# A change to a kernel

A Trainium2 kernel in raw Bass. Each change is traced through the code before it is run; then its result is given, and at the end why.

## The inputs

From the reference program:

~~~python
kernel_name = 'mk_prb_d1_jaxref_r8_591e25'
~~~

The reference program's inputs, by name, type and shape:

~~~text
L0_attn_x: float32 [8, 256, 128]
L0_attn_WQ: float32 [16, 8, 128]
L0_attn_WK: float32 [16, 8, 128]
L0_attn_WV: float32 [16, 8, 128]
L0_attn_WO: float32 [128, 128]
L0_attn_gamma: float32 [128]
L0_attn_beta: float32 [128]
L0_ffn_expert_tokens: float32 [8, 128]
L0_ffn_W1: float32 [8, 128, 512]
L0_ffn_b1: float32 [8, 512]
L0_ffn_W2: float32 [8, 512, 512]
L0_ffn_b2: float32 [8, 512]
L0_ffn_W3: float32 [8, 512, 128]
L0_ffn_b3: float32 [8, 128]
~~~

## The kernel

This version passes the check below. Parts that the changes do not touch are left out, as marked.

~~~python
import numpy as np
import concourse.bass as bass
from concourse import mybir
F32 = mybir.dt.float32
F32R = mybir.dt.float32r
BF16 = mybir.dt.bfloat16
I32 = mybir.dt.int32
U32 = mybir.dt.uint32
ALU = mybir.AluOpType
ACT = mybir.ActivationFunctionType
AX = mybir.AxisListType
NTOK, D, HID, NEXP = 2048, 128, 512, 8
NTT = NTOK // 128
NB, SEQ, NHEAD = 8, 256, 16
NT = 39
NTP = 40
LATE = 3
C_ID, C_MASK, C_BLK, C_CEN = 0, 128, 256, 384
C_TAB = 512
C_P = 1536
C_IT = 1537
C_K = 1577
C_L = 1593
C_G = 1657
C_REP = 1661
C_N = 2173
B_IO, B_TRI, B_ONE, B_LM = 0, 128, 256, 384
B_N = 448
# ... lines 29 to 60 left out
class Queue:
    def __init__(self, sem):
        self.sem, self.n, self.ops = sem, 0, []
    def __call__(self, fn, *needs, sig=True):
        self.ops.append((fn, [x for x in needs if x is not None], sig))
        if sig:
            self.n += 1
            return (self.sem, self.n)
    def dma(self, fn, done, *needs):
        self.ops.append((fn, [x for x in needs if x is not None], done.sem))
        done.n += 16
        return (done.sem, done.n)
    def emit(self, eng):
        seen = {}
        for fn, needs, sig in self.ops:
            for sem, value in (x for n in needs for x in (n if isinstance(n, list) else [n])):
                if seen.get(sem.name, 0) < value:
                    eng.wait_ge(sem, value)
                    seen[sem.name] = value
            ins = fn()
            if sig is True:
                ins.then_inc(self.sem, 1)
            elif sig is not False:
                ins.then_inc(sig, 16)
class DmaSem:
    def __init__(self, sem):
        self.sem, self.n = sem, 0
def moe_retention_kernel(nc, x, wqkv, wvo, gb, etokT, w1, w2, w3, b1t, b23, cf, cb, out):
    def at(name, cols, dt, off, parts=128):
        return nc.alloc_sbuf_tensor_at(name, [parts, cols], dt, offset=off)
    R0 = 16512
    W2H, W2L = R0, R0 + 65536
    W1O, W3O = R0 + 131072, R0 + 147456
# ... lines 94 to 100 left out
    b3s = at("b3s", 8 * 128, F32, B3O)
    o = F0
    ident = at("ident", 128, F32, o); o += 512
# ... lines 104 to 107 left out
    b1s = at("b1s", 32, F32, o); o += 128
# ... lines 109 to 120 left out
    o = G0
    cs = at("cs", 384, F32, o); o += 1536
    small = at("small", C_REP - C_P, F32, o); o += 512
    cbs = at("cbs", B_N, BF16, o); o += 896
    wq = at("wq", 512, F32, o); o += 2048
    et = at("et", 8, F32, o); o += 32
    mv = at("mv", 32, F32, o); o += 128
    st = at("st", 96, F32, o); o += 384
    vs = at("vs", 128, F32, o); o += 512
    qr = [at("qr0", 256, F32, o), at("qr1", 256, F32, o + 1024)]; o += 2048
    kr = [at("kr0", 256, F32, o), at("kr1", 256, F32, o + 1024)]; o += 2048
    qh = at("qh", 256, F32R, o); o += 1024
    rstd = at("rstd", 16, F32, o); o += 96
    wv = at("wv", 256, F32, o); o += 1024
    gbt = at("gbt", 2, F32, o); o += 32
    xr = [at(f"xr{i}", 256, F32, o + 1024 * i) for i in range(2)]; o += 2048
    rt = at("rt", 256, F32, o); o += 1024
    sq = at("sq", 256, F32, o); o += 1024
    rn = at("rn", 256, F32, o); o += 1024
    ob = at("ob", 256, F32, o); o += 1024
    vr = at("vr", 32, F32, o); o += 128
    eps = at("eps", 1, F32, o); o += 32
    assert o <= 229368, o
    A0 = W2H + 40960
    B0 = W2L + 40960
    C0, D0, E0 = W3O + 10240, B2O, W1O + 10240
    o = A0
    oh = [at(f"oh{i}", 128, BF16, o + 256 * i) for i in range(8)]; o += 2048
    bt = at("bt", 16 * NTP, BF16, o); o += 1280
    s1 = at("s1", 128, F32, A0)
    cm = at("cm", 128, F32, A0 + 512)
    sc = at("sc", 128, F32, A0 + 1024)
    s0 = at("s0", 128, F32, A0 + 1536)
    msk = at("msk", 128, BF16, A0 + 2048)
    ne = at("ne", 8, F32, A0 + 2304)
    ce = at("ce", 8, F32, A0 + 2336)
    be = at("be", 8, F32, A0 + 2368)
    dst = at("dst", 32, F32, A0 + 2400)
    dsi = at("dsi", 32, I32, A0 + 2528)
    dhi = at("dhi", 32, I32, A0 + 2656)
    dlo = at("dlo", 32, I32, A0 + 2784)
    dtf = at("dtf", 32, F32, o); o += 128
    dpf = at("dpf", 32, F32, o); o += 128
    tbh = at("tbh", 2 * NTP, F32, o); o += 320
    tbg = at("tbg", NTP, F32, o); o += 160
    tbe = at("tbe", NTP, F32, o - 480 - 256)
    assert o <= A0 + 4096
    xnt = at("xnt", 2048, F32, A0 + 4096)
    pt = [at(f"pt{i}", 512, F32, A0 + 12288 + 2048 * i) for i in range(6)]
    qx = at("qx", 4096, F32R, B0)
    xn = at("xn", 2048, F32, B0)
    kst = [at(f"kst{i}", 1024, F32R, B0 + 16384 + 4096 * i) for i in range(2)]
    gt = at("gt", 1024, BF16, B0 + 20480)
    eq = at("eq", 1024, BF16, B0 + 22528)
    vm = [at(f"vm{i}", 640, F32, C0 + 2560 * i) for i in range(2)]
    kt = at("kt", 128, F32, C0 + 5120)
    smt = at("smt", 128, F32, C0 + 5632)
    tab = at("tab", 1024, F32, D0)
    tmp = at("tmp", 512, F32, E0)
    repf = at("repf", 512, F32, A0 + 12288 + 10240)
    repm = at("repm", 2048, F32R, D0 + 4096)
    ql = at("ql", 256, F32R, E0 + 2048)
    kh = at("kh", 256, F32R, E0 + 4096)
    kl = at("kl", 256, F32R, E0 + 5120)
    ps = [nc.alloc_psum_tensor(f"ps{i}", [128, 512], F32) for i in range(8)]
    xnd = nc.dram_tensor("xnd", (NTOK, D), F32, kind="Internal").ap()
    cmask, cblk, ccen = (cs[:, 128 * i:128 * i + 128] for i in range(3))
    pcol = small[:, C_P - C_P:C_P - C_P + 1]
    iot = small[:, C_IT - C_P:C_IT - C_P + NTP]
    grp = lambda g: small[:, C_G - C_P + g:C_G - C_P + g + 1]
    k128 = small[:, C_K - C_P:C_K - C_P + 16]
    lm8 = small[:, C_L - C_P:C_L - C_P + 64]
    b_io, b_tri, b_one = (cbs[:, 128 * i:128 * i + 128] for i in range(3))
    b_lm = cbs[:, B_LM:B_LM + 64]
    S = lambda name: nc.alloc_semaphore(name)
    pe, act, dve, pool, sp = (Queue(S(f"q_{n}")) for n in ("pe", "act", "dve", "pool", "sp"))
    d_const, d_x, d_xn = DmaSem(S("d_const")), DmaSem(S("d_x")), DmaSem(S("d_xn"))
    d_bias, d_w1, d_w3, d_b2 = DmaSem(S("d_bias")), DmaSem(S("d_w1")), DmaSem(S("d_w3")), DmaSem(S("d_b2"))
    d_xr = [DmaSem(S(f"d_xr{i}")) for i in range(2)]
    d_stg = [DmaSem(S(f"d_stg{i}")) for i in range(4)]
    d_g = [DmaSem(S(f"d_g{i}")) for i in range(4)]
    d_s = DmaSem(S("d_s"))
    V, A, G, T = nc.vector, nc.scalar, nc.gpsimd, nc.tensor
    r3 = lambda ap, a, b: ap.rearrange("p (a b) -> p a b", a=a, b=b)
    xt = x.rearrange("(t p) d -> p t d", p=128)
    xv = xn[:].rearrange("p (t d) -> p t d", d=128)
    d_x4 = [DmaSem(S(f"d_x{i}")) for i in range(4)]
    e_x = []
    for i in range(4):
        e_x.append(sp.dma(lambda i=i: nc.sync.dma_start(xv[:, 4 * i:4 * i + 4, :], xt[:, 4 * i:4 * i + 4, :]), d_x4[i]))
    for dst_, src_ in ((ident[:], cf[:, 0:128]), (cs[:], cf[:, 128:512]), (small[:], cf[:, C_P:C_REP]),
                       (tmp[:, 0:B_N], cb), (et[:], etokT), (wq[:], wqkv), (wv[:], wvo), (gbt[:], gb),
                       (tab[:], cf[:, C_TAB:C_TAB + 1024]), (repf[:], cf[:, C_REP:C_N])):
        e_c = act.dma(lambda a=dst_, b=src_: nc.scalar.dma_start(a, b), d_const)
    for c in range(2):
        e_vz = pool(lambda c=c: G.memset(vm[c][:], 0.0))
    act.dma(lambda: nc.scalar.dma_start(b1s[:], b1t), d_bias)
    e_b = act.dma(lambda: nc.scalar.dma_start(b3s[:], b23[:, 4096:5120].partition_broadcast(128)), d_bias)
    def load1(es, *needs):
        return act.dma(lambda: nc.scalar.dma_start(w1s[:].rearrange("p (e k) -> p e k", e=8)[:, es],
                                                   w1[es].rearrange("e p k -> p e k")), d_w1, *needs)
    def load3(es, *needs):
        return act.dma(lambda: nc.scalar.dma_start(
            w3s[:].rearrange("p (e c k) -> p e c k", e=8, c=4)[:, es].rearrange("p e c k -> p (e c) k"),
            w3[es].rearrange("e (c p) k -> p (e c) k", p=128)), d_w3, *needs)
    load1(slice(0, 8 - LATE))
    load3(slice(0, 8 - LATE))
    w2src = w2.rearrange("e (c p) k -> e c p k", p=128)
    pieces = []
    for e in range(8):
        for c in range(4):
            pieces.append((w2src[e, c], w2h[:, e * 2048 + c * 512:][:, 0:512], w2l[:, e * 2048 + c * 512:][:, 0:512]))
    last_lo = [None] * 4
    staged = [0]
    highs, lows = {}, {}
    EARLY = 4 * (8 - LATE)
    RING = EARLY + 4
    d_raw = [DmaSem(S(f"d_raw{i}")) for i in range(4)]
    def load(i):
        loaded.append(sp.dma(lambda: nc.sync.dma_start(stg[i % 4][:], pieces[i][0]), d_stg[i % 4], last_lo[i % 4]))
    def high_part(i, *needs, on=None):
        src, hi, lo = pieces[i]
        raw = stg[i % 4][:] if i < RING else lo.bitcast(F32)
        eng, copy = on or (act, A.copy)
        highs[i] = eng(lambda: copy(hi, raw), loaded[i], *needs)
    def low_part(i, *needs, on=None):
        src, hi, lo = pieces[i]
        raw = stg[i % 4][:] if i < RING else lo.bitcast(F32)
        eng, sub = on or (dve, V.tensor_tensor)
        lows[i] = eng(lambda: sub(lo, raw, hi, ALU.subtract), highs[i], *needs)
        if i < RING:
            last_lo[i % 4] = lows[i]
    def stage():
        i = staged[0]
        staged[0] += 1
        high_part(i)
        low_part(i, on=(pool, G.tensor_tensor))
        if i + 4 < RING:
            load(i + 4)
    def load_raw(*needs):
        for j in range(4):
            e, c = divmod(RING + 2 * j, 4)
            dst = w2l[:, e * 2048 + c * 512:][:, 0:1024].bitcast(F32)
            loaded.extend(2 * [sp.dma(lambda e=e, c=c, dst=dst: nc.sync.dma_start(
                r3(dst, 2, 512), w2src[e, c:c + 2].rearrange("c p k -> p c k")), d_raw[j], *needs)])
    loaded = []
    for i in range(4):
        load(i)
    e_eps = dve(lambda: V.memset(eps[:], 1e-5))
    for t in range(16):
        e = dve(lambda t=t: V.bn_stats(st[:, 6 * t:6 * t + 6], xn[:, 128 * t:128 * t + 128]), e_x[t // 4])
    for t in range(16):
        e = dve(lambda t=t: V.bn_aggr(mv[:, 2 * t:2 * t + 2], st[:, 6 * t:6 * t + 6]), e)
    mvv = mv[:].rearrange("p (t k) -> p t k", k=2)
    e = act(lambda: A.activation(rstd[:], mvv[:, :, 1], ACT.Sqrt, bias=eps[:]), e)
    e = dve(lambda: V.reciprocal(rstd[:], rstd[:]), e)
    e_xn = []
    for t in range(16):
        e_xn.append(dve(lambda t=t: V.tensor_scalar(xn[:, 128 * t:128 * t + 128], xn[:, 128 * t:128 * t + 128],
                                                  mv[:, 2 * t:2 * t + 1], rstd[:, t:t + 1], ALU.subtract, ALU.mult), e))
    e_cb = dve(lambda: V.tensor_copy(cbs[:], tmp[:, 0:B_N]), e_c)
    e_st = sp.dma(lambda: nc.sync.dma_start(xnd.rearrange("(t p) d -> p t d", p=128), xv), d_xn, e_xn[15])
    psd = ps[6][:, 256:392]
    e_xt = []
    for g in range(5):
        for t in range(4 * g, 4 * g + 4 if g < 4 else 0):
            e = e_tr = pe(lambda t=t, g=g: T.transpose(ps[g][:, 128 * (t % 4):128 * (t % 4) + 128],
                                                xn[:, 128 * t:128 * t + 128], ident[:]), e_xn[t], e_c)
        if g < 4:
            e_xt.append(act(lambda g=g: A.copy(xnt[:, 512 * g:512 * g + 512], ps[g][:]), e))
        for t in range(4 * g - 4 if g else 0, 4 * g):
            e_sc = pe(lambda t=t: T.matmul(psd[:, 8 * t:8 * t + 8], xnt[:, 128 * t:128 * t + 128], et[:],
                                           start=True, stop=True, skip_group_check=True), e_xt[g - 1])
    for g in range(4):
        e_rep = pool(lambda g=g: G.tensor_scalar(r3(repm[:], 4, 512)[:, :, 128 * g:128 * g + 128], r3(repf[:], 4, 128),
                                                 grp(g), None, ALU.mult), e_c)
    e_qz = pool(lambda: G.memset(qx[:].bitcast(F32), 0.0), e_st, e_tr)
    e_b3 = pool(lambda: G.tensor_scalar(b3s[:], b3s[:], 0.5, None, ALU.mult), e_b)
    state = {}
    def dispatch():
        def step(fn, *needs):
            state["e"] = dve(fn, state.get("e"), *needs)
        scv = r3(sc[:], 16, 8)
        s_oth = scv.unsqueeze(2).to_broadcast([128, 16, 8, 8])
        s_own = scv.unsqueeze(3).to_broadcast([128, 16, 8, 8])
        four = lambda a: a.rearrange("p (t e f) -> p t e f", t=16, e=8)
        step(lambda: V.tensor_copy(sc[:], psd[:, 0:128]), e_sc, e_st)
        step(lambda: V.tensor_tensor(four(gt[:]), s_oth, s_own, ALU.is_gt))
        yield
        step(lambda: V.tensor_tensor(four(eq[:]), s_oth, s_own, ALU.is_equal))
        yield
        step(lambda: V.tensor_tensor(r3(eq[:], 16, 64), r3(eq[:], 16, 64),
                                     b_lm.unsqueeze(1).to_broadcast([128, 16, 64]), ALU.mult), e_cb)
        step(lambda: V.tensor_tensor(gt[:], gt[:], eq[:], ALU.add))
        yield
        step(lambda: V.tensor_reduce(s0[:], r3(gt[:], 128, 8), AX.X, ALU.add))
        R["gt"] = state["e"]
        step(lambda: V.tensor_scalar(msk[:], s0[:], 2.0, None, ALU.is_lt))
        e_m = state["e"]
        mv3 = r3(msk[:], 16, 8)
        pe(lambda: T.matmul(psd[:, 0:128], b_tri, msk[:], start=True, stop=False, skip_group_check=True), e_m, sig=False)
        for t in range(16):
            e_p = pe(lambda t=t: T.matmul(
                r3(psd[:, 8 * (t + 1):136], 16 - t, 8), b_one,
                mv3[:, t:t + 1, :].to_broadcast([128, 16 - t, 8]), start=False, stop=(t == 15), skip_group_check=True))
        yield
        step(lambda: V.tensor_copy(ne[:], psd[:, 128:136]), e_p)
        step(lambda: V.tensor_tensor(r3(cm[:], 8, 16), ne[:].unsqueeze(2).to_broadcast([128, 8, 16]),
                                     k128.unsqueeze(1).to_broadcast([128, 8, 16]), ALU.is_gt))
        step(lambda: V.tensor_reduce(ce[:], r3(cm[:], 8, 16), AX.X, ALU.add))
        step(lambda: V.tensor_tensor(r3(cm[:, 0:64], 8, 8), ce[:].unsqueeze(1).to_broadcast([128, 8, 8]),
                                     r3(lm8, 8, 8), ALU.mult))
        step(lambda: V.tensor_reduce(be[:], r3(cm[:, 0:64], 8, 8), AX.X, ALU.add))
        step(lambda: V.scalar_tensor_tensor(r3(s0[:], 16, 8), be[:].unsqueeze(1).to_broadcast([128, 16, 8]), 128.0,
                                            r3(psd[:, 0:128], 16, 8), ALU.mult, ALU.add))
        R["psd"] = state["e"]
        yield
        step(lambda: V.scalar_tensor_tensor(s1[:], s0[:], 1.0, msk[:], ALU.add, ALU.mult))
        step(lambda: V.tensor_reduce(dst[:, 0:16], r3(s1[:], 16, 8), AX.X, ALU.max))
        step(lambda: V.tensor_scalar(dst[:, 0:16], dst[:, 0:16], -1.0, None, ALU.add))
        step(lambda: V.scalar_tensor_tensor(s1[:], s0[:], -8192.0, msk[:], ALU.add, ALU.mult))
        step(lambda: V.tensor_reduce(dst[:, 16:32], r3(s1[:], 16, 8), AX.X, ALU.min))
        step(lambda: V.tensor_scalar(dst[:, 16:32], dst[:, 16:32], 8192.0, None, ALU.add))
        step(lambda: V.tensor_copy(dsi[:], dst[:]))
        step(lambda: V.tensor_scalar(dhi[:], dsi[:], 7, None, ALU.logical_shift_right))
        step(lambda: V.tensor_scalar(dlo[:], dsi[:], 127, None, ALU.bitwise_and))
        step(lambda: V.tensor_copy(dtf[:], dhi[:]))
        step(lambda: V.tensor_copy(dpf[:], dlo[:]))
        step(lambda: V.memset(ex[:], 0.0))
        for e_ in range(1, 8):
            step(lambda e_=e_: V.scalar_tensor_tensor(ex[:], iot, be[:, e_:e_ + 1], ex[:], ALU.is_ge, ALU.add))
        step(lambda: V.tensor_copy(exi[:], ex[:]))
        yield
        e0, used = state["e"], None
        bt3 = bt[:].rearrange("p (i k c) -> p i k c", i=8, k=2)
        for j in range(4):
            i8 = slice(8 * j, 8 * j + 8)
            for i in range(8 * j + 4, 8 * j + 8):
                e_oh = pool(lambda i=i: G.tensor_scalar(oh[i % 8][:], b_io, dpf[:, i:i + 1], None, ALU.is_equal),
                            used, e0)
            yield
            t1 = iot[:, 8 * (j % 2) + 1:8 * (j % 2) + 9]
            e = dve(lambda i8=i8: V.tensor_tensor(bt3[:, :, 1, :], iot.unsqueeze(1).to_broadcast([128, 8, NTP]),
                                                  dtf[:, i8].unsqueeze(2).to_broadcast([128, 8, NTP]), ALU.is_equal),
                    e0, used)
            dve(lambda t1=t1: V.tensor_tensor(bt3[:, :, 0, :], bt3[:, :, 1, :],
                                              t1.unsqueeze(2).to_broadcast([128, 8, NTP]), ALU.mult), e)
            e = dve(lambda: V.tensor_scalar(bt3[:, :, 1, :], bt3[:, :, 1, :], pcol, None, ALU.mult), e)
            for i in range(8 * j, 8 * j + 4):
                e = dve(lambda i=i: V.tensor_scalar(oh[i % 8][:], b_io, dpf[:, i:i + 1], None, ALU.is_equal), used)
# ... lines 371 to 376 left out
                R["psd"] = dve(lambda: V.tensor_copy(tbh[:], psd[:, 0:2 * NTP]), used)
            else:
                R["psd"] = dve(lambda: V.tensor_tensor(tbh[:], tbh[:], psd[:, 0:2 * NTP], ALU.add), used, R["psd"])
# ... lines 380 to 386 left out
        step(lambda: V.tensor_copy(sidx[:], tbe[:]))
        yield
    disp = dispatch()
    ov = out.rearrange("(b c p) d -> b p c d", p=128, c=2)
    xrv = x.rearrange("(b c p) d -> b p c d", p=128, c=2)
    mm = lambda o_, l, r, s=True, p=True: T.matmul(o_, l, r, start=s, stop=p, skip_group_check=True)
    R = {}
    d_ob = DmaSem(S("d_ob"))
    tabv = {0: tab[:, 0:512], 1: tab[:, 512:1024]}
    def proj(b, n):
        xs = xnt[:, 256 * b:256 * b + 256]
        for k in range(2):
            R["proj", n, b] = pe(lambda k=k: mm(ps[n][:, 256 * k:256 * k + 256], wq[:, 256 * n + 128 * k:256 * n + 128 * k + 128], xs),
                   R.get(("qx", 0, b - 1)) if n == 0 else R.get(("kst", 0, b - 1)), e_xt[b // 2], e_c)
    def rotate(b, n):
        dstb = (qr, kr)[n][b % 2]
        hi, lo = ((qh, ql), (kh, kl))[n]
        e = dve(lambda: V.tensor_tensor(tmp[:], ps[n][:], tabv[n], ALU.mult), R["proj", n, b], e_cb, R.get("tmp"))
        R["tmp"] = R["rot", n, b] = dve(lambda: V.tensor_tensor(dstb[:], tmp[:, 0:256], tmp[:, 256:512], ALU.add), e,
                                        R.get(("cross", b - 2)), R.get(("kt", b - 2)))
        e = act(lambda: A.copy(hi[:], dstb[:]), R["tmp"], R.get(("rep", n, b - 1)))
        R["lo", n, b] = pool(lambda: G.tensor_tensor(lo[:], dstb[:], hi[:], ALU.subtract), e, R.get(("rep", n, b - 1)))
    def stack(b, n):
        hi, lo = ((qh, ql), (kh, kl))[n]
        bank = ((ps[0], ps[5]), (ps[1], ps[0]))[n]
        free = (R["kst", 1, b], R.get(("qx", 1, b - 1))) if n == 0 else (R["rot", 1, b], R["rot", 0, b])
        for g in range(4):
            cols = slice(256 * (g // 2), 256 * (g // 2) + 256)
            for k, (src, s_) in enumerate(((hi, True), (lo, False))):
                w = repm[:, 1024 * n + 512 * k + 128 * g:1024 * n + 512 * k + 128 * g + 128]
                e = pe(lambda g=g, src=src, s_=s_, w=w, cols=cols: mm(bank[g % 2][:, cols], w, src[:], s_, not s_),
                       R["lo", n, b], free[g % 2], e_rep)
            R["rep", n, g, b] = R["rep", n, b] = e
    def unstack_k(b):
        for i, bank, eng, copy in ((0, ps[1], act, A.copy), (1, ps[0], dve, V.tensor_copy)):
            R["kst", i, b] = eng(lambda i=i, bank=bank, copy=copy: copy(
                kst[b % 2][:].rearrange("p (j i c) -> p j i c", j=2, i=2)[:, :, i, :], r3(bank[:], 2, 256)),
                                 R["rep", 1, 2 + i, b], R.get(("sc", b - 2)), R.get("gt"))
    def unstack_q(b, i):
        qv = qx[:].rearrange("p (j i m c) -> p j i m c", j=2, i=2, m=4)
        R["qx", i, b] = []
        for eng, copy, ms in ((act, A.copy, (0, 1)), (dve, V.tensor_copy, (2, 3))):
            for m in ms:
                rows = slice(32 * m, 32 * m + 32)
                e = eng(lambda m=m, rows=rows, copy=copy: copy(
                    qv[rows, :, i, m, :], r3(ps[(0, 5)[i]][rows, :], 2, 256)),
                    R["rep", 0, 2 + i, b], R.get(("sc", b - 1)), e_qz)
            R["qx", i, b].append(e)
    def projv(b):
        for c in range(2):
            R["v", b] = pe(lambda c=c: mm(ps[2][:, 128 * c:128 * c + 128],
                                          xnt[:, 256 * b + 128 * c:256 * b + 128 * c + 128], wv[:, 0:128]),
                           R.get(("smt", b - 1)), R.get(("vm", b - 1)))
    def unpackv(b):
        for c in range(2):
            R["vm", b] = act(lambda c=c: A.copy(
                vm[c][:].rearrange("p (g m u) -> p g m u", g=4, m=4)[:, :, :, 0:8],
                ps[2][:, 128 * c:128 * c + 128].rearrange("p (g m u) -> p g m u", g=4, m=4)),
                R["v", b], R.get(("av", b - 1)), e_vz)
        R["vs", b] = act(lambda: A.copy(vs[:], ps[2][:, 0:128]), R["v", b], R.get(("s", b - 1)))
    def ktrans(b):
        e = pe(lambda: T.transpose(ps[2][:, 256:384], kr[b % 2][:, 0:128], ident[:]), R["rot", 1, b], R["vs", b])
        R["kt", b] = act(lambda: A.copy(kt[:], ps[2][:, 256:384]), e, R.get(("s", b - 1)))
    def smat(b):
        R["s", b] = pe(lambda: mm(ps[2][:, 384:512], kt[:], vs[:]), R["kt", b])
        R["smt", b] = dve(lambda: V.tensor_tensor(smt[:], ps[2][:, 384:512], cblk, ALU.mult), R["s", b],
                          R.get(("cross", b - 1)))
    def score(b, i):
        c, g = divmod(i, 4)
        n = 8 * b + i
        bank, p = 3 + n % 2, pt[n % 6]
        qv = qx[:].rearrange("p (g m c i) -> p g m c i", g=4, m=4, c=2)
        R["sc", b] = pe(lambda: mm(r3(ps[bank][:], 4, 128), kst[b % 2][:, 256 * g + 128 * c:256 * g + 128 * c + 128],
                                   qv[:, g, :, c, :]),
                        R["qx", g % 2, b], R["kst", g % 2, b], R.get(("evac", n - 2)))
        if i in (1, 2, 7):
            e = R["evac", n] = act(lambda: A.copy(p[:], ps[bank][:]), R["sc", b], R.get(("avn", n - 6)), e_rep)
            R["p", n] = pool(lambda: G.affine_select(out=r3(p[:], 4, 128), in_=r3(p[:], 4, 128),
                                                     compare_op=ALU.is_ge, fill=0.0, base=0,
                                                     pattern=[[0, 4], [1, 128]], channel_multiplier=-1), e)
        else:
            R["p", n] = R["evac", n] = dve(lambda: V.tensor_tensor(
                r3(p[:], 4, 128), r3(ps[bank][:], 4, 128), cmask.unsqueeze(1).to_broadcast([128, 4, 128]), ALU.mult),
                R["sc", b], R.get(("avn", n - 6)), e_rep)
    def cross(b):
        R["cross", b] = pe(lambda: mm(ps[6][:, 128:256], smt[:], qr[b % 2][:, 128:256], True, False), R["smt", b],
                           R.get(("rt", b - 1)), R.get("psd"))
    def av(b, c):
        for m in range(4):
            for g in range(4):
                n = 8 * b + 4 * c + g
                e = pe(lambda m=m, g=g, n=n: mm(ps[6][32 * g:32 * g + 32, 128 * c:128 * c + 128],
                                                vm[c][:, 160 * g + 32 * m:160 * g + 32 * m + 32],
                                                pt[n % 6][:, 128 * m:128 * m + 128], c == 0 and m == 0, m == 3),
                       R["p", n], R["vm", b], R.get(("rt", b - 1)), R.get("psd"))
                R["avn", n] = R["av", b] = e
    def evac(b):
        R["rt"] = R["rt", b] = act(lambda: A.copy(rt[:], ps[6][:, 0:256]), R["av", b], R.get(("cen", b - 1)))
    def centre(b):
        for c in range(2):
            e = pe(lambda c=c: mm(ps[7][:, 128 * c:128 * c + 128], rt[:, 128 * c:128 * c + 128], ccen),
                   R["rt", b], R.get(("base", b - 1)))
        R["cen", b] = e
        e = act(lambda: A.activation(sq[:], ps[7][:, 0:256], ACT.Square), e, R.get(("y", b - 1)))
        e = dve(lambda: V.tensor_reduce(vr[:], r3(sq[:], 32, 8), AX.X, ALU.add), e, R.get(("rn", b - 1)))
        R["sd", b] = act(lambda: A.activation(vr[:], vr[:], ACT.Sqrt, bias=eps[:], scale=0.125), e)
    def norm(b):
        e = dve(lambda: V.reciprocal(vr[:], vr[:]), R["sd", b])
        R["rn", b] = dve(lambda: V.tensor_tensor(r3(rn[:], 32, 8), r3(ps[7][:, 0:256], 32, 8),
                                                 vr[:].unsqueeze(2).to_broadcast([128, 32, 8]), ALU.mult), e,
                         R.get(("back", b - 1)))
    def back(b):
        for c in range(2):
            R["back", b] = pe(lambda c=c: T.transpose(ps[7][:, 256 + 128 * c:384 + 128 * c],
                                                      rn[:, 128 * c:128 * c + 128], ident[:]),
                              R["rn", b], R.get(("an", b - 1)))
        R["an", b] = act(lambda: A.activation(sq[:], ps[7][:, 256:512], ACT.Identity, bias=gbt[:, 1:2],
                                              scale=gbt[:, 0:1]), R["back", b])
    def load_x(b):
        R["xr", b] = sp.dma(lambda: nc.sync.dma_start(xr[b % 2][:].rearrange("p (c d) -> p c d", c=2), xrv[b]),
                            d_xr[b % 2], R.get(("base", b - 2)))
    def wout(b):
        for c in range(2):
            R["y", b] = pe(lambda c=c: mm(ps[7][:, 128 * c:128 * c + 128], sq[:, 128 * c:128 * c + 128],
                                          wv[:, 128:256]), R["an", b])
        R["base", b] = dve(lambda: V.tensor_tensor(ob[:], ps[7][:, 0:256], xr[b % 2][:], ALU.add), R["y", b], R["xr", b],
                           R.get(("ost", b - 1)))
        if b + 2 < NB:
            load_x(b + 2)
        R["ost", b] = sp.dma(lambda: nc.sync.dma_start(ov[b], ob[:].rearrange("p (c d) -> p c d", c=2)),
                             d_ob, R["base", b])
    X = {}
    regs, vregs, ready = {}, {}, {}
    def gather(t, *needs):
        X["g", t] = pool.dma(lambda: nc.gpsimd.indirect_dma_start(
            xg[t % 4][:], None, xnd, bass.IndirectOffsetOnAxis(ap=gidx[:, t:t + 1], axis=0)),
            d_g[t % 4], X.get(("xT", t - 4)), state["e"], e_st, *needs)
    def xtrans(t, *needs):
        X["xT", t] = pe(lambda: T.transpose(ps[5][:, 0:128], xg[t % 4][:], ident[:]), X["g", t], X.get(("x", t - 1)), *needs)
        X["x", t] = act(lambda: A.copy(xf[t % 2][:], ps[5][:, 0:128]), X["xT", t], X.get(("L1", t - 2)))
    def loadreg(t):
        regs[t] = nc.tensor.value_load(exi[0:1, t:t + 1], min_val=0, max_val=7)
    def fetch(t, *needs):
        def copy():
            vregs[t] = nc.vector.value_load(exi[0:1, t:t + 1], min_val=0, max_val=7)
            return V.tensor_copy(w1c[:], w1s[:, bass.ds(vregs[t] * 512, 512)])
        X["w1", t] = dve(copy, X.get(("L1", t - 1)), ready["w1"], state["e"], *needs)
    def layer1(t, *needs):
        def piece(c):
            if c == 0 and t < 2:
                loadreg(t)
            return mm(ps[0][:, 128 * c:128 * c + 128], w1c[:, 128 * c:128 * c + 128], xf[t % 2][:])
        for c in range(4):
            X["L1", t] = pe(lambda c=c: piece(c), X["x", t], X.get(("b1", t - 1)), X["w1", t])
    def bias1(t, *needs):
        X["b1", t] = dve(lambda: V.tensor_tensor(
            r3(g1[:], 4, 128), r3(ps[0][:], 4, 128),
            b1s[:, bass.ds(vregs[t] * 4, 4)].unsqueeze(2).to_broadcast([128, 4, 128]), ALU.add),
            X["L1", t], X.get(("h1l", t - 1)), e_b, *needs)
        if t + 1 < NT:
            fetch(t + 1)
    def gelu1(t):
        X["g1", t] = act(lambda: A.activation(g1[:], g1[:], ACT.Gelu), X["b1", t])
    def high(t):
        X["h1h", t] = act(lambda: A.copy(h1h[:], g1[:]), X["g1", t], X.get(("L2", t - 1)))
    def low(t):
        X["h1l", t] = dve(lambda: V.tensor_tensor(h1l[:], g1[:], h1h[:], ALU.subtract), X["h1h", t], X.get(("L2", t - 1)))
    load_x(0)
    load_x(1)
    proj(0, 1)
    proj(0, 0)
    rotate(0, 1)
    rotate(0, 0)
    next(disp)
    stack(0, 1)
    unstack_k(0)
    stack(0, 0)
    unstack_q(0, 0)
    unstack_q(0, 1)
    next(disp)
    projv(0)
    unpackv(0)
    for b in range(NB):
        more = b + 1 < NB
        if b == NB - 2:
            gather(0)
        score(b, 0)
        if more:
            proj(b + 1, 1)
            rotate(b + 1, 1)
        score(b, 1)
        if b:
# ... lines 579 to 581 left out
        if more:
            proj(b + 1, 0)
        score(b, 3)
        if more:
            rotate(b + 1, 0)
        smat(b)
        if b:
            norm(b - 1)
        if not more:
            gather(1, R["smt", b])
            for i in (20, 21):
                high_part(i, R["v", b], state["e"])
        if staged[0] < EARLY:
            stage()
        for _ in range(0 if b else 3):
            next(disp)
        score(b, 4)
        next(disp, None)
        av(b, 0)
        if more:
            stack(b + 1, 1)
            unstack_k(b + 1)
        else:
            xtrans(0, R["qx", 1, b])
            fetch(0, R["kt", b], *R["qx", 0, b])
            for i in (22, 23):
                high_part(i, R["v", b], state["e"])
        score(b, 5)
        if b:
            next(disp, None)
        if staged[0] < EARLY:
            stage()
        if b:
            back(b - 1)
        score(b, 6)
        if not more:
# ... lines 618 to 620 left out
        score(b, 7)
        next(disp, None)
        if more:
            stack(b + 1, 0)
# ... lines 625 to 631 left out
        if not more:
            load_raw(R["sc", b])
            low_part(20, R["sc", b])
            gather(3, R["p", 8 * b + 6])
        if b:
# ... lines 637 to 640 left out
        if not more:
            e_w3b = load3(slice(8 - LATE, 8), R["av", b], R["cross", b], R["s", b])
        evac(b)
        if more:
            unpackv(b + 1)
        if staged[0] < EARLY:
            stage()
    assert next(disp, None) is None
    def layer2(t):
        bank = ps[2]
        def rhs(w, c):
            return w[:, bass.ds(regs[t] * 2048 + 512 * c, 512)]
        for c in range(4):
            cc = slice(128 * c, 128 * c + 128)
            pe(lambda c=c, cc=cc: mm(bank[:], h1h[:, cc], rhs(w2l, c), c == 0, False), X["h1l", t],
               X.get(("b2", t - 1)), *ready["w2"], sig=False)
            pe(lambda c=c, cc=cc: mm(bank[:], h1l[:, cc], rhs(w2h, c), False, False), sig=False)
            X["L2", t] = pe(lambda c=c, cc=cc: mm(bank[:], h1h[:, cc], rhs(w2h, c), False, c == 3))
            if c == 1 and t + 2 < NT:
                pe(lambda: loadreg(t + 2), sig=False)
        if t + 1 < NT:
            high(t + 1)
        X["b2", t] = dve(lambda: V.tensor_tensor(g2[:], bank[:], b2s[:, bass.ds(vregs[t] * 512, 512)], ALU.add),
                         X["L2", t], X.get(("T2", t - 1)), *ready["end"])
        X["g2", t] = act(lambda: A.activation(g2[:], g2[:], ACT.Gelu), X["b2", t])
        if t + 1 < NT:
            low(t + 1)
    def trans2(t):
        for c in range(4):
            X["T2", t] = pe(lambda c=c: T.transpose(ps[3][:, 128 * c:128 * c + 128], g2[:, 128 * c:128 * c + 128],
                                                    ident[:]), X["g2", t], X.get(("h2", t - 1)))
        X["h2", t] = act(lambda: A.copy(h2t[t % 2][:], ps[3][:]), X["T2", t], X.get(("L3", t - 2)))
    def layer3(t):
        bank = ps[4][:, 0:128]
        def rhs(c):
            return w3s[:, bass.ds(regs[t] * 512 + 128 * c, 128)]
        for c in range(4):
            X["L3", t] = pe(lambda c=c: mm(bank, h2t[t % 2][:, 128 * c:128 * c + 128], rhs(c), c == 0, c == 3),
                            X["h2", t], X.get(("ys", t - 1)), e_w3b)
        X["ys", t] = dve(lambda: V.scalar_tensor_tensor(ys[t % 2][:], bank, 0.5, b3s[:, bass.ds(vregs[t] * 128, 128)],
                                                        ALU.mult, ALU.add), X["L3", t], X.get(("add", t - 2)), e_b3)
    def scatter(t):
        X["add", t] = pool.dma(lambda: nc.gpsimd.indirect_dma_start(
            out, bass.IndirectOffsetOnAxis(ap=sidx[:, t:t + 1], axis=0), ys[t % 2][:], None,
            bounds_check=NTOK - 1, oob_is_err=False, compute_op=ALU.add),
            d_s, X["ys", t], X.get(("add", t - 1)), R["ost", NB - 1])
# ... lines 687 to 691 left out
    after = [R["av", NB - 1], R["v", NB - 1]]
# ... lines 693 to 695 left out
        low_part(i, on=on_pool[1])
# ... lines 697 to 735 left out
    with nc.Block() as block:
        @block.sync
        def _(eng):
            sp.emit(eng)
        @block.scalar
        def _(eng):
            act.emit(eng)
        @block.vector
        def _(eng):
            dve.emit(eng)
        @block.gpsimd
        def _(eng):
            pool.emit(eng)
        @block.tensor
        def _(eng):
            pe.emit(eng)
def kernel(**inputs):
# ... lines 753 to 759 left out
    cf, cb = constants()
# ... lines 761 to 773 left out
    aps = {k: nc.dram_tensor(f"in_{k}", v.shape, mybir.dt.from_np(v.dtype), kind="ExternalInput").ap()
           for k, v in arrays.items()}
    out = nc.dram_tensor("out_0", (NTOK, D), F32, kind="ExternalOutput").ap()
# ... lines 777 to 780 left out
~~~

## The check

Each version is built for the chip and then run in the instruction-level simulator with its race detector on. The run must end, and the outputs must be finite and agree with the reference within bounds. A version can fail by a data race, a semaphore race, a deadlock, NaN or inf, wrong values, a read of memory that it has not written, or a refusal by the build. The simulator fills memory that was never written with NaN and refuses most reads of bytes that still belong to an earlier tile.

## Change 1, to the kernel above

~~~diff
--- before.py
+++ after.py
@@ -130,7 +130,8 @@
     qr = [at("qr0", 256, F32, o), at("qr1", 256, F32, o + 1024)]; o += 2048
     kr = [at("kr0", 256, F32, o), at("kr1", 256, F32, o + 1024)]; o += 2048
     qh = at("qh", 256, F32R, o); o += 1024
-    rstd = at("rstd", 16, F32, o); o += 96
+    rstd = at("rstd", 16, F32, o); o += 64
+    o += 32
     wv = at("wv", 256, F32, o); o += 1024
     gbt = at("gbt", 2, F32, o); o += 32
     xr = [at(f"xr{i}", 256, F32, o + 1024 * i) for i in range(2)]; o += 2048
@@ -140,6 +141,7 @@
     ob = at("ob", 256, F32, o); o += 1024
     vr = at("vr", 32, F32, o); o += 128
     eps = at("eps", 1, F32, o); o += 32
+    nb = at("nb", 16, F32, o); o += 64
     assert o <= 229368, o
     A0 = W2H + 40960
     B0 = W2L + 40960
@@ -168,7 +170,7 @@
     xnt = at("xnt", 2048, F32, A0 + 4096)
     pt = [at(f"pt{i}", 512, F32, A0 + 12288 + 2048 * i) for i in range(6)]
     qx = at("qx", 4096, F32R, B0)
-    xn = at("xn", 2048, F32, B0)
+    xn = at("xn", 2048, F32, A0 + 12288)
     kst = [at(f"kst{i}", 1024, F32R, B0 + 16384 + 4096 * i) for i in range(2)]
     gt = at("gt", 1024, BF16, B0 + 20480)
     eq = at("eq", 1024, BF16, B0 + 22528)
@@ -177,6 +179,7 @@
     smt = at("smt", 128, F32, C0 + 5632)
     tab = at("tab", 1024, F32, D0)
     tmp = at("tmp", 512, F32, E0)
+    tmp2 = at("tmp2", B_N, F32, A0 + 3072)
     repf = at("repf", 512, F32, A0 + 12288 + 10240)
     repm = at("repm", 2048, F32R, D0 + 4096)
     ql = at("ql", 256, F32R, E0 + 2048)
@@ -208,14 +211,24 @@
     e_x = []
     for i in range(4):
         e_x.append(sp.dma(lambda i=i: nc.sync.dma_start(xv[:, 4 * i:4 * i + 4, :], xt[:, 4 * i:4 * i + 4, :]), d_x4[i]))
-    for dst_, src_ in ((ident[:], cf[:, 0:128]), (cs[:], cf[:, 128:512]), (small[:], cf[:, C_P:C_REP]),
-                       (tmp[:, 0:B_N], cb), (et[:], etokT), (wq[:], wqkv), (wv[:], wvo), (gbt[:], gb),
-                       (tab[:], cf[:, C_TAB:C_TAB + 1024]), (repf[:], cf[:, C_REP:C_N])):
-        e_c = act.dma(lambda a=dst_, b=src_: nc.scalar.dma_start(a, b), d_const)
+    d_id, d_w = DmaSem(S("d_id")), DmaSem(S("d_w"))
+    for done, dst_, src_ in ((d_id, ident[:], cf[:, 0:128]), (d_w, wq[:], wqkv), (d_w, small[:], cf[:, C_P:C_REP]),
+                             (d_w, repf[:], cf[:, C_REP:C_N]), (d_w, tab[:], cf[:, C_TAB:C_TAB + 1024]),
+                             (d_const, et[:], etokT), (d_const, wv[:], wvo), (d_const, tmp2[:], cb),
+                             (d_const, cs[:], cf[:, 128:512]), (d_const, gbt[:], gb), (d_bias, b1s[:], b1t),
+                             (d_bias, b3s[:], b23[:, 4096:5120].partition_broadcast(128))):
+        e = act.dma(lambda a=dst_, b=src_: nc.scalar.dma_start(a, b), done)
+        if done is d_id:
+            e_id = e
+        elif done is d_w:
+            e_w = e
+        elif done is d_const:
+            e_c = e
+        else:
+            e_b = e
     for c in range(2):
         e_vz = pool(lambda c=c: G.memset(vm[c][:], 0.0))
-    act.dma(lambda: nc.scalar.dma_start(b1s[:], b1t), d_bias)
-    e_b = act.dma(lambda: nc.scalar.dma_start(b3s[:], b23[:, 4096:5120].partition_broadcast(128)), d_bias)
+    e_qz = pool(lambda: G.memset(qx[:].bitcast(F32), 0.0))
     def load1(es, *needs):
         return act.dma(lambda: nc.scalar.dma_start(w1s[:].rearrange("p (e k) -> p e k", e=8)[:, es],
                                                    w1[es].rearrange("e p k -> p e k")), d_w1, *needs)
@@ -223,8 +236,6 @@
         return act.dma(lambda: nc.scalar.dma_start(
             w3s[:].rearrange("p (e c k) -> p e c k", e=8, c=4)[:, es].rearrange("p e c k -> p (e c) k"),
             w3[es].rearrange("e (c p) k -> p (e c) k", p=128)), d_w3, *needs)
-    load1(slice(0, 8 - LATE))
-    load3(slice(0, 8 - LATE))
     w2src = w2.rearrange("e (c p) k -> e c p k", p=128)
     pieces = []
     for e in range(8):
@@ -264,38 +275,46 @@
             loaded.extend(2 * [sp.dma(lambda e=e, c=c, dst=dst: nc.sync.dma_start(
                 r3(dst, 2, 512), w2src[e, c:c + 2].rearrange("c p k -> p c k")), d_raw[j], *needs)])
     loaded = []
-    for i in range(4):
-        load(i)
-    e_eps = dve(lambda: V.memset(eps[:], 1e-5))
-    for t in range(16):
-        e = dve(lambda t=t: V.bn_stats(st[:, 6 * t:6 * t + 6], xn[:, 128 * t:128 * t + 128]), e_x[t // 4])
-    for t in range(16):
-        e = dve(lambda t=t: V.bn_aggr(mv[:, 2 * t:2 * t + 2], st[:, 6 * t:6 * t + 6]), e)
+    dve(lambda: V.memset(eps[:], 1e-5))
     mvv = mv[:].rearrange("p (t k) -> p t k", k=2)
-    e = act(lambda: A.activation(rstd[:], mvv[:, :, 1], ACT.Sqrt, bias=eps[:]), e)
-    e = dve(lambda: V.reciprocal(rstd[:], rstd[:]), e)
-    e_xn = []
-    for t in range(16):
-        e_xn.append(dve(lambda t=t: V.tensor_scalar(xn[:, 128 * t:128 * t + 128], xn[:, 128 * t:128 * t + 128],
-                                                  mv[:, 2 * t:2 * t + 1], rstd[:, t:t + 1], ALU.subtract, ALU.mult), e))
-    e_cb = dve(lambda: V.tensor_copy(cbs[:], tmp[:, 0:B_N]), e_c)
-    e_st = sp.dma(lambda: nc.sync.dma_start(xnd.rearrange("(t p) d -> p t d", p=128), xv), d_xn, e_xn[15])
     psd = ps[6][:, 256:392]
-    e_xt = []
-    for g in range(5):
-        for t in range(4 * g, 4 * g + 4 if g < 4 else 0):
-            e = e_tr = pe(lambda t=t, g=g: T.transpose(ps[g][:, 128 * (t % 4):128 * (t % 4) + 128],
-                                                xn[:, 128 * t:128 * t + 128], ident[:]), e_xn[t], e_c)
-        if g < 4:
-            e_xt.append(act(lambda g=g: A.copy(xnt[:, 512 * g:512 * g + 512], ps[g][:]), e))
-        for t in range(4 * g - 4 if g else 0, 4 * g):
-            e_sc = pe(lambda t=t: T.matmul(psd[:, 8 * t:8 * t + 8], xnt[:, 128 * t:128 * t + 128], et[:],
-                                           start=True, stop=True, skip_group_check=True), e_xt[g - 1])
-    for g in range(4):
-        e_rep = pool(lambda g=g: G.tensor_scalar(r3(repm[:], 4, 512)[:, :, 128 * g:128 * g + 128], r3(repf[:], 4, 128),
-                                                 grp(g), None, ALU.mult), e_c)
-    e_qz = pool(lambda: G.memset(qx[:].bitcast(F32), 0.0), e_st, e_tr)
-    e_b3 = pool(lambda: G.tensor_scalar(b3s[:], b3s[:], 0.5, None, ALU.mult), e_b)
+    e_sd, e_xn, e_xt = [], [], []
+    def stats(g):
+        for t in range(4 * g, 4 * g + 4):
+            e = dve(lambda t=t: V.bn_stats(st[:, 6 * t:6 * t + 6], xn[:, 128 * t:128 * t + 128]), e_x[g])
+        for t in range(4 * g, 4 * g + 4):
+            e = dve(lambda t=t: V.bn_aggr(mv[:, 2 * t:2 * t + 2], st[:, 6 * t:6 * t + 6]), e)
+        e_sd.append(act(lambda: A.activation(rstd[:, 4 * g:4 * g + 4], mvv[:, 4 * g:4 * g + 4, 1], ACT.Sqrt,
+                                             bias=eps[:]), e))
+    def normalise(g):
+        gs = slice(4 * g, 4 * g + 4)
+        e = dve(lambda: V.reciprocal(rstd[:, gs], rstd[:, gs]), e_sd[g])
+        e_nb = dve(lambda: V.scalar_tensor_tensor(nb[:, gs], mvv[:, gs, 0], -1.0, rstd[:, gs], ALU.mult, ALU.mult), e)
+        for t in range(4 * g, 4 * g + 4):
+            c = slice(128 * t, 128 * t + 128)
+            if t % 2:
+                e_xn.append(act(lambda t=t, c=c: A.activation(xn[:, c], xn[:, c], ACT.Identity, bias=nb[:, t:t + 1],
+                                                              scale=rstd[:, t:t + 1]), e_nb))
+            else:
+                e_xn.append(dve(lambda t=t, c=c: V.tensor_scalar(xn[:, c], xn[:, c], mv[:, 2 * t:2 * t + 1],
+                                                                 rstd[:, t:t + 1], ALU.subtract, ALU.mult), e))
+    def transpose_x(g):
+        bank = ps[(3, 4, 7, 2)[g]]
+        for t in range(4 * g, 4 * g + 4):
+            e = pe(lambda t=t: T.transpose(bank[:, 128 * (t % 4):128 * (t % 4) + 128],
+                                           xn[:, 128 * t:128 * t + 128], ident[:]), e_xn[t], e_id)
+        e_xt.append(act(lambda: A.copy(xnt[:, 512 * g:512 * g + 512], bank[:]), e))
+    def expert_scores(g):
+        for t in range(4 * g, 4 * g + 4):
+            e = pe(lambda t=t: T.matmul(psd[:, 8 * t:8 * t + 8], xnt[:, 128 * t:128 * t + 128], et[:],
+                                        start=True, stop=True, skip_group_check=True), e_xt[g], e_c)
+        return e
+    def rep_groups(gs, eng, mul):
+        for g in gs:
+            e = eng(lambda g=g: mul(r3(repm[:], 4, 512)[:, :, 128 * g:128 * g + 128], r3(repf[:], 4, 128), grp(g)), e_w)
+        return e
+    def halve_bias():
+        return pool(lambda: G.tensor_scalar(b3s[:], b3s[:], 0.5, None, ALU.mult), e_b)
     state = {}
     def dispatch():
         def step(fn, *needs):
@@ -304,7 +323,7 @@
         s_oth = scv.unsqueeze(2).to_broadcast([128, 16, 8, 8])
         s_own = scv.unsqueeze(3).to_broadcast([128, 16, 8, 8])
         four = lambda a: a.rearrange("p (t e f) -> p t e f", t=16, e=8)
-        step(lambda: V.tensor_copy(sc[:], psd[:, 0:128]), e_sc, e_st)
+        step(lambda: V.tensor_copy(sc[:], psd[:, 0:128]), e_sc)
         step(lambda: V.tensor_tensor(four(gt[:]), s_oth, s_own, ALU.is_gt))
         yield
         step(lambda: V.tensor_tensor(four(eq[:]), s_oth, s_own, ALU.is_equal))
@@ -316,6 +335,7 @@
         step(lambda: V.tensor_reduce(s0[:], r3(gt[:], 128, 8), AX.X, ALU.add))
         R["gt"] = state["e"]
         step(lambda: V.tensor_scalar(msk[:], s0[:], 2.0, None, ALU.is_lt))
+        yield
         e_m = state["e"]
         mv3 = r3(msk[:], 16, 8)
         pe(lambda: T.matmul(psd[:, 0:128], b_tri, msk[:], start=True, stop=False, skip_group_check=True), e_m, sig=False)
@@ -323,7 +343,6 @@
             e_p = pe(lambda t=t: T.matmul(
                 r3(psd[:, 8 * (t + 1):136], 16 - t, 8), b_one,
                 mv3[:, t:t + 1, :].to_broadcast([128, 16 - t, 8]), start=False, stop=(t == 15), skip_group_check=True))
-        yield
         step(lambda: V.tensor_copy(ne[:], psd[:, 128:136]), e_p)
         step(lambda: V.tensor_tensor(r3(cm[:], 8, 16), ne[:].unsqueeze(2).to_broadcast([128, 8, 16]),
                                      k128.unsqueeze(1).to_broadcast([128, 8, 16]), ALU.is_gt))
@@ -346,10 +365,12 @@
         step(lambda: V.tensor_scalar(dlo[:], dsi[:], 127, None, ALU.bitwise_and))
         step(lambda: V.tensor_copy(dtf[:], dhi[:]))
         step(lambda: V.tensor_copy(dpf[:], dlo[:]))
+        yield
         step(lambda: V.memset(ex[:], 0.0))
         for e_ in range(1, 8):
             step(lambda e_=e_: V.scalar_tensor_tensor(ex[:], iot, be[:, e_:e_ + 1], ex[:], ALU.is_ge, ALU.add))
         step(lambda: V.tensor_copy(exi[:], ex[:]))
+        yield
         yield
         e0, used = state["e"], None
         bt3 = bt[:].rearrange("p (i k c) -> p i k c", i=8, k=2)
@@ -397,11 +418,11 @@
         xs = xnt[:, 256 * b:256 * b + 256]
         for k in range(2):
             R["proj", n, b] = pe(lambda k=k: mm(ps[n][:, 256 * k:256 * k + 256], wq[:, 256 * n + 128 * k:256 * n + 128 * k + 128], xs),
-                   R.get(("qx", 0, b - 1)) if n == 0 else R.get(("kst", 0, b - 1)), e_xt[b // 2], e_c)
+                   R.get(("qx", 0, b - 1)) if n == 0 else R.get(("kst", 0, b - 1)), e_xt[b // 2], e_w)
     def rotate(b, n):
         dstb = (qr, kr)[n][b % 2]
         hi, lo = ((qh, ql), (kh, kl))[n]
-        e = dve(lambda: V.tensor_tensor(tmp[:], ps[n][:], tabv[n], ALU.mult), R["proj", n, b], e_cb, R.get("tmp"))
+        e = dve(lambda: V.tensor_tensor(tmp[:], ps[n][:], tabv[n], ALU.mult), R["proj", n, b], e_w, R.get("tmp"))
         R["tmp"] = R["rot", n, b] = dve(lambda: V.tensor_tensor(dstb[:], tmp[:, 0:256], tmp[:, 256:512], ALU.add), e,
                                         R.get(("cross", b - 2)), R.get(("kt", b - 2)))
         e = act(lambda: A.copy(hi[:], dstb[:]), R["tmp"], R.get(("rep", n, b - 1)))
@@ -436,7 +457,7 @@
         for c in range(2):
             R["v", b] = pe(lambda c=c: mm(ps[2][:, 128 * c:128 * c + 128],
                                           xnt[:, 256 * b + 128 * c:256 * b + 128 * c + 128], wv[:, 0:128]),
-                           R.get(("smt", b - 1)), R.get(("vm", b - 1)))
+                           R.get(("smt", b - 1)), R.get(("vm", b - 1)), e_xt[3], e_c)
     def unpackv(b):
         for c in range(2):
             R["vm", b] = act(lambda c=c: A.copy(
@@ -458,16 +479,16 @@
         qv = qx[:].rearrange("p (g m c i) -> p g m c i", g=4, m=4, c=2)
         R["sc", b] = pe(lambda: mm(r3(ps[bank][:], 4, 128), kst[b % 2][:, 256 * g + 128 * c:256 * g + 128 * c + 128],
                                    qv[:, g, :, c, :]),
-                        R["qx", g % 2, b], R["kst", g % 2, b], R.get(("evac", n - 2)))
+                        R["qx", g % 2, b], R["kst", g % 2, b], R.get(("evac", n - 2)), e_xt[n % 2])
         if i in (1, 2, 7):
-            e = R["evac", n] = act(lambda: A.copy(p[:], ps[bank][:]), R["sc", b], R.get(("avn", n - 6)), e_rep)
+            e = R["evac", n] = act(lambda: A.copy(p[:], ps[bank][:]), R["sc", b], R.get(("avn", n - 6)), e_rep, e_st, e_c)
             R["p", n] = pool(lambda: G.affine_select(out=r3(p[:], 4, 128), in_=r3(p[:], 4, 128),
                                                      compare_op=ALU.is_ge, fill=0.0, base=0,
                                                      pattern=[[0, 4], [1, 128]], channel_multiplier=-1), e)
         else:
             R["p", n] = R["evac", n] = dve(lambda: V.tensor_tensor(
                 r3(p[:], 4, 128), r3(ps[bank][:], 4, 128), cmask.unsqueeze(1).to_broadcast([128, 4, 128]), ALU.mult),
-                R["sc", b], R.get(("avn", n - 6)), e_rep)
+                R["sc", b], R.get(("avn", n - 6)), e_rep, e_st, e_c)
     def cross(b):
         R["cross", b] = pe(lambda: mm(ps[6][:, 128:256], smt[:], qr[b % 2][:, 128:256], True, False), R["smt", b],
                            R.get(("rt", b - 1)), R.get("psd"))
@@ -551,21 +572,42 @@
         X["h1h", t] = act(lambda: A.copy(h1h[:], g1[:]), X["g1", t], X.get(("L2", t - 1)))
     def low(t):
         X["h1l", t] = dve(lambda: V.tensor_tensor(h1l[:], g1[:], h1h[:], ALU.subtract), X["h1h", t], X.get(("L2", t - 1)))
+    stats(0)
+    stats(1)
+    e_rep = [rep_groups((0, 1), pool, lambda o_, i_, m: G.tensor_scalar(o_, i_, m, None, ALU.mult)),
+             rep_groups((2, 3), act, lambda o_, i_, m: A.activation(o_, i_, ACT.Identity, scale=m))]
+    normalise(0)
+    transpose_x(0)
+    proj(0, 1)
+    stats(2)
+    normalise(1)
+    transpose_x(1)
+    rotate(0, 1)
+    proj(0, 0)
+    stats(3)
+    normalise(2)
+    transpose_x(2)
+    rotate(0, 0)
+    normalise(3)
+    e_st = sp.dma(lambda: nc.sync.dma_start(xnd.rearrange("(t p) d -> p t d", p=128), xv), d_xn, *e_xn)
     load_x(0)
     load_x(1)
-    proj(0, 1)
-    proj(0, 0)
-    rotate(0, 1)
-    rotate(0, 0)
-    next(disp)
+    for i in range(4):
+        load(i)
+    transpose_x(3)
     stack(0, 1)
     unstack_k(0)
+    expert_scores(0)
+    expert_scores(1)
     stack(0, 0)
     unstack_q(0, 0)
     unstack_q(0, 1)
-    next(disp)
+    e_cb = dve(lambda: V.tensor_copy(cbs[:], tmp2[:]), e_c)
+    expert_scores(2)
+    e_sc = expert_scores(3)
     projv(0)
     unpackv(0)
+    next(disp)
     for b in range(NB):
         more = b + 1 < NB
         if b == NB - 2:
@@ -593,8 +635,6 @@
                 high_part(i, R["v", b], state["e"])
         if staged[0] < EARLY:
             stage()
-        for _ in range(0 if b else 3):
-            next(disp)
         score(b, 4)
         next(disp, None)
         av(b, 0)
@@ -607,8 +647,7 @@
             for i in (22, 23):
                 high_part(i, R["v", b], state["e"])
         score(b, 5)
-        if b:
-            next(disp, None)
+        next(disp, None)
         if staged[0] < EARLY:
             stage()
         if b:
@@ -645,6 +684,10 @@
             unpackv(b + 1)
         if staged[0] < EARLY:
             stage()
+        if b == 0:
+            load1(slice(0, 8 - LATE))
+            load3(slice(0, 8 - LATE))
+            e_b3 = halve_bias()
     assert next(disp, None) is None
     def layer2(t):
         bank = ps[2]
~~~

### Trace

1. Hunks in order.
   - `rstd` advance is split 64+32, so the total is the same. `nb` adds 64 bytes.
   - `xn` moves from `B0` to `A0 + 12288`.
   - New `tmp2` (448 F32) at `A0 + 3072`.
   - Constants split over `d_id`, `d_w`, `d_const`, `d_bias`; `cb` now lands in `tmp2`.
   - `e_qz` memset of `qx` moves to the start and loses its waits.
   - Early `load1`/`load3` and the bias halving move to the end of trip b=0.
   - LayerNorm becomes `stats`, `normalise`, `transpose_x`, `expert_scores`, with banks 3, 4, 7, 2.
   - `dispatch`: one wait dropped, yields moved and added.
   - Waits changed in `proj`, `rotate`, `projv`, `score`.
   - New prologue order; fewer `next(disp)` calls in trip 0.

2. `xn` takes `A0+12288` to `A0+20480`, which is `pt[0]` to `pt[3]`; `repf` is `pt[5]`, at `A0+22528`. Could a score overwrite `xn` before its store or its transposes? Score evacuations now wait on `e_rep, e_st, e_c`. `e_st` is the full `d_xn` count of the store. The transposes precede the scores on TensorE, whose matmuls the Trainium skill's TensorE page says complete in program order. `emit` flattens the list `e_rep`. Closed by `e_rep, e_st, e_c` and the evacuations' wait on `R["sc", b]`.

3. `qx` at `B0` is now zeroed with no waits. Its former tenant `xn` is gone, and `unstack_q` still waits `e_qz`. Gate `gt`/`eq` start at `B0+20480`, past the 16384 bytes of `qx`. No conflict there.

4. `tmp2`: 448 F32 is 1792 bytes, so it spans `A0+3072` to `A0+4864`. `xnt = at("xnt", 2048, F32, A0 + 4096)` begins at `A0+4096`. The two share 768 bytes: `tmp2` columns 256 to 447 and `xnt` columns 0 to 191. Columns 256 to 447 of the constants are `B_ONE` and `B_LM`.

5. Are the writes ordered? `tmp2` is filled by `(d_const, tmp2[:], cb)` on the scalar queue, with no needs. The first writer of `xnt` is `A.copy(xnt[:, 0:512], bank[:])` in `transpose_x(0)`. It waits for a TensorE transpose, which waits for `e_xn[0..3]` and `e_id`. Those rest on `e_x`, the statistics and `d_id`. The scalar `rep_groups` ahead of it waits `e_w`, that is `d_w`.

6. None of these is `d_const`. Could the shared scalar queue order the DMA before the copy? The Trainium skill's DMA page says that only the full completion semaphore shows that data has landed, and that completion is not FIFO per issuing engine. Waiting on `d_w` therefore says nothing about the `tmp2` DMA, which is issued after all `d_w` transfers. Nothing else on the scalar queue waits `d_const` before the copy. The DMA write and the ScalarE write to these 768 bytes are unordered: a data race on every schedule.

7. Values as well. `e_cb` copies `tmp2` to `cbs` on VectorE after both `rotate(0, ...)`, which come after `e_xt[0]`. If the DMA lands first, `b_one` and `b_lm` hold normalised tokens. If it lands last, `xnt` columns 0 to 191 hold constants when `proj` or the expert scores read them. Either way a result is damaged.

8. `tmp2` also covers `bt` from `A0+3072` and the `dtf`, `dpf`, `tbh`, `tbg` block. Those are written by `dispatch` steps after `e_cb` on VectorE. The `A0+2400` to `A0+2912` scratch (`dst` to `dlo`) lies below it. No further conflict.

9. `gt` and `eq` occupy `B0+20480` to `B0+24576`, exactly `kst[1]`. `unstack_k(1)` guards them with `R.get("gt")`, set in the fourth section of `dispatch`. Before, two prologue `next` calls and three in trip 0 ran, plus the one after `score(b, 4)`, so it was set. Now the printed calls ahead of `unstack_k(1)` are one in the prologue and one after `score(0, 4)`. The second ends after the `eq` comparison, so the get yields None.

10. Could left-out lines 579 to 581 advance the generator? They are three lines beginning with the body of `if b:`, and `score(b, 2)` is printed nowhere else, so they cannot be counted with certainty. On the printed lines, ScalarE writes `kst[1]` columns 0 to 255 and 512 to 767 while VectorE still has to multiply `eq` and reduce `gt`. The VectorE half of `unstack_k(1)` itself precedes those steps in its queue. This is a second race and wrong masks, later than the first.

11. PSUM: `transpose_x` uses banks 3, 4, 7, 2, while `proj` uses 1 and 0. `score` waits `e_xt[n % 2]` for banks 3 and 4, and `projv` waits `e_xt[3]` for bank 2. Bank 7 is next used by `centre`, whose chain runs through later ScalarE work. `expert_scores` writes bank 6 after `e_c`, and the `sc` copy waits `e_sc`, the last matmul. These hold.

12. `nb` feeds an Identity activation as bias with `rstd` as scale; both are `[128,1]` F32 operands written under `e_nb`, so they are legal and ordered. The `A.activation` writing `repm` takes `scale=m`, covered by `e_w`.

13. `load1`/`load3` later: five experts fill 10240 bytes of `w1s` and of `w3s`, ending at `E0` and `C0`. No temporary lies below those, so the move is harmless. `e_b3` is set before layer 3 is called.

14. Weighing: the `tmp2`/`xnt` overlap is met first, in the prologue, and is unordered on any schedule. The `gt`/`kst[1]` overlap follows in trip 0. Wrong values would come only at the end, so the race detector is expected to report a data race first.

Verdict before the run: it fails with a data race (chance of passing: 3 in 100).

### Result

The version failed with a data race.

~~~text
RaceCondition: Single-core race (core 0)
WRITE(xnt_131) without proper synchronization with prior op WRITE(tmp2_150) that updates d_const to 48, but this WRITE only waited on d_const >= 0. The prior op is SDMA packets on HWDGE queue of Activation (qActDynamicHW) engines 0,1,2,3,4,5,6,7,8,9,10,11,12,13,14,15 (#7 on engine 0).
Prior Instruction I-262 : ACT DMACopy out=[dt.float32@tmp2_150_set:[[448, 128], [1, 448]]] in=[dt.float32@in_cb_set:[[448, 128], [1, 448]]] queue=qActDynamicHW mode=Copy oob_is_err=True cce_op=AluOpType.bypass single_packet=False ant_dge_precooked=True  update:S[d_const]+=16
Current Instruction I-278 : ACT TensorCopy wait:S[q_pe]>=4 out=[dt.float32@xnt_131_set:[[2048, 128], [1, 512]]] in=[dt.float32@ps3_set:[[512, 128], [1, 512]]]  update:S[q_act]++1
~~~

## Trying a fix

Steps 4 to 6 found it: I-262 writes `tmp2_150` for `d_const` 48, while I-278, the first `xnt_131` copy, waits only for `q_pe` 4. `tmp2` needs bytes that `xnt` spares, such as `pt[4]`. Step 9's `gt`/`eq` overlap needs room outside `kst[1]` too.

~~~diff
--- before.py
+++ after.py
@@ -173,6 +173,6 @@
     xn = at("xn", 2048, F32, A0 + 12288)
     kst = [at(f"kst{i}", 1024, F32R, B0 + 16384 + 4096 * i) for i in range(2)]
-    gt = at("gt", 1024, BF16, B0 + 20480)
-    eq = at("eq", 1024, BF16, B0 + 22528)
+    gt = at("gt", 1024, BF16, D0 + 12288)
+    eq = at("eq", 1024, BF16, D0 + 14336)
     vm = [at(f"vm{i}", 640, F32, C0 + 2560 * i) for i in range(2)]
     kt = at("kt", 128, F32, C0 + 5120)
@@ -180,5 +180,5 @@
     tab = at("tab", 1024, F32, D0)
     tmp = at("tmp", 512, F32, E0)
-    tmp2 = at("tmp2", B_N, F32, A0 + 3072)
+    tmp2 = at("tmp2", B_N, F32, A0 + 20480)
     repf = at("repf", 512, F32, A0 + 12288 + 10240)
     repm = at("repm", 2048, F32R, D0 + 4096)
~~~

`tmp2` ends 256 bytes before `repf`, beyond `xn`; the first `pt[4]` write follows `e_cb` on VectorE, with waits between. `gt` and `eq` take the 4096 bytes behind `repm`, the tail of `b2s` if that is 16384 bytes, so `unstack_k(1)` no longer meets them. The left-out load of `b2s` likely waits for late work. The risks are that load and the new count of `next(disp)` sections against left-out lines; a pass is the likelier outcome. Chance of passing: 77 in 100.

The patched version read memory that it had not written, or went out of bounds.

~~~text
RuntimeError: Attempt to read data for sbuf tensor gidx_56 (id: 13) accessed memory that's uninitialized
~~~

### A second try, on top of the first

The `tmp2` race is gone; a fault it hid now shows: `gidx_56` is read unwritten. Only `gather` is printed reading `gidx`, and `gather(0)` is called first, at `b == NB - 2`. Its writer is likely in the left-out end of `dispatch`. Printed `next` calls before it were 2 + 5 + 5*3 = 22; now they are 1 + 3 + 15 = 19. The change also added two yields net: the one after `msk` replaces the one after the matmuls, and two stand beside `ex`. The generator is thus behind at `gather(0)`, and `state["e"]` names an earlier step. The repair must supply the missing sections before `gather(0)`; five make up for the three calls and two yields. In trip 0 before `score(b, 4)`, where three calls were removed, they stand ahead of `unstack_k(1)` and make the `j` loop start after `score(0, 7)` as in the passing kernel.

~~~diff
--- before.py
+++ after.py
@@ -636,4 +636,6 @@
         if staged[0] < EARLY:
             stage()
+        for _ in range(0 if b else 5):
+            next(disp)
         score(b, 4)
         next(disp, None)
~~~

The ninth printed call, after `score(0, 7)`, now enters the `j` loop, as the seventh did in the passing kernel; left-out calls shift both alike. `gather(0)` then finds the same progress as before the change. The bank 6 matmuls of the ranking again precede `av(0, 0)`, and `R["gt"]` is set before `unstack_k(1)`. What remains is a fault later in the run, such as the left-out load over `gt` and `eq`, or wrong values. Chance of passing: 84 in 100.

The patched version passed the check.

The run confirms both moves and the five calls together, in the simulator; the patched version was not run on a chip. The patch cures the `tmp2` overlap and lets `dispatch` catch up before `gather(0)`. It gives up the spreading of the ranking over trip 0. The new calls set `R["gt"]` before `unstack_k(1)`, so the move of `gt` and `eq` is not proven needed. The writer of `gidx` and the load over `b2s` were guessed at left-out lines.

## Why change 1 failed

The deciding rule is the Trainium skill's DMA page: only the full completion count shows that data has landed. Before the change `cb` was staged in `tmp` at `E0`, away from `xnt`, and `rotate` waited for `e_cb`.

A chip would be harmed: either the constants or the transposed tokens lose bytes, whichever write lands last.

The runs showed a second fault. `gather` takes its wait from `state["e"]` when it is called, so every `dispatch` section that writes `gidx` must be advanced first. A `Queue` gives an instruction's count only when that instruction is added, so `gather` gets no wait for a section that has not been advanced. The passing kernel reached that point because its calls of `next(disp)` were enough for its yields; the change altered both.

The trace in hindsight. Steps 4 to 6 decided it, and the first run's message bears them out.

Steps 9 and 10 counted the `next(disp)` calls that the change removed, but asked only about `gt`, `eq` and `kst[1]`. That race was never run: the failing version stopped earlier, and both patched versions had moved the tiles. The same lag reached `gidx`, which the trace did not follow, and the second run stopped there. The damaged values of step 7 were also not run, though they follow from the byte overlap.

To carry over. When a change adds a staging tile at a hand-picked offset, add its byte length and compare its range with every tile in use at the same time. If the staging tile is used first on shared bytes, the neighbour's first writer must be ordered after the last read of the staging tile, and that read after the DMA's completion. When it moves yields or drops calls of `next`, recount the sections done before each consumer of the generator's results.
